# Attention row-max broadcast staged through DRAM, with score pairs placed earlier in the TensorE step plans

A Trainium2 kernel in raw Bass, reviewed for correctness before it was run.

## The reference

~~~python
import numpy as np
import jax
import jax.numpy as jnp
def _softmax(x, axis=-1):
    return jax.nn.softmax(x, axis=axis)
def _gelu(x):
    return jax.nn.gelu(x, approximate=True)
def _silu(x):
    return jax.nn.silu(x)
def _sigmoid(x):
    return jax.nn.sigmoid(x)
def _layernorm(x, axis=-1, eps=1e-05):
    m = jnp.mean(x, axis=axis, keepdims=True)
    v = jnp.var(x, axis=axis, keepdims=True)
    return (x - m) / jnp.sqrt(v + eps)
def _scatter_add(tgt, idx, src, axis=0):
    return tgt.at[idx].add(src)
def _segment_sum(src, seg, n):
    return jax.ops.segment_sum(src, seg, n)
kernel_name = 'mk_adj_resnorm_d4_adj_r2_b09a2d'
def setup_inputs(seed: int=0):
    np.random.seed(seed)
    _w = jnp.asarray
    def _rec_inputs():
        import jax
        import jax.numpy as jnp
        _gk = jax.random.key(seed)
        x = -0.003407 + 1.001 * jax.random.normal(jax.random.fold_in(_gk, 1), (1354, 128), jnp.float32)
        _a = jax.random.bernoulli(jax.random.fold_in(_gk, 2), 0.0014771, (1354, 1354))
        _a = jnp.logical_or(_a, jnp.swapaxes(_a, -1, -2))
        _a = jnp.logical_or(_a, jnp.eye(1354, dtype=bool))
        _af = _a.astype(jnp.float32)
        _af = _af * jax.random.uniform(jax.random.fold_in(_gk, 3), (1354, 1354), jnp.float32, 0.05, 5.06092)
        adj = _af
        return (x, adj)
    x, adj = _rec_inputs()
    def _L0_gnn_setup():
        import jax, jax.numpy as jnp
        import numpy as np
        N = 512
        D = 128
        H = 8
        key = jax.random.key(seed)
        ks = jax.random.split(key, 7)
        s = (D * H) ** (-0.5)
        return {'x': jax.random.normal(ks[0], (N, D), dtype=jnp.float32), 'spatial_encoding': jax.random.normal(ks[1], (N, N), dtype=jnp.float32), 'edge_encoding': jax.random.normal(ks[2], (N, N), dtype=jnp.float32), 'Wq': jax.random.normal(ks[3], (D * H, D), dtype=jnp.float32) * s, 'Wk': jax.random.normal(ks[4], (D * H, D), dtype=jnp.float32) * s, 'Wv': jax.random.normal(ks[5], (D * H, D), dtype=jnp.float32) * s, 'Wo': jax.random.normal(ks[6], (D, D * H), dtype=jnp.float32) * s}
    _L0_gnn_all = _L0_gnn_setup()
    _L0_gnn_in = {k: v for k, v in _L0_gnn_all.items() if k in ('Wq', 'Wk', 'Wv', 'Wo')}
    del _L0_gnn_all
    def _L1_gnn_setup():
        import jax, jax.numpy as jnp
        import numpy as np
        N = 8192
        U = 128
        AVG_DEGREE = 32
        key = jax.random.key(seed)
        kx, ka, kw = jax.random.split(key, 3)
        x = jax.random.normal(kx, (N, U), dtype=jnp.float32)
        adj = (jax.random.uniform(ka, (N, N)) < AVG_DEGREE / N).astype(jnp.float32)
        W = jax.random.normal(kw, (U, U), dtype=jnp.float32) * 0.05
        b = jnp.zeros((U,), dtype=jnp.float32)
        return {'x': x, 'adj': adj, 'W': W, 'b': b}
    _L1_gnn_all = _L1_gnn_setup()
    _L1_gnn_in = {k: v for k, v in _L1_gnn_all.items() if k in ('W', 'b')}
    del _L1_gnn_all
    def _L2_gnn_setup():
        import jax, jax.numpy as jnp
        import numpy as np
        N, F, UNITS = (8192, 128, 128)
        key = jax.random.key(seed)
        k1, k2, k3 = jax.random.split(key, 3)
        features = jax.random.normal(k1, (N, F), dtype=jnp.float32)
        A = jax.random.uniform(k2, (N, N), dtype=jnp.float32)
        kernel = jax.random.normal(k3, (F, UNITS), dtype=jnp.float32) * (1.0 / np.sqrt(F))
        bias = jnp.zeros((UNITS,), dtype=jnp.float32)
        return {'features': features, 'A': A, 'kernel': kernel, 'bias': bias}
    _L2_gnn_all = _L2_gnn_setup()
    _L2_gnn_in = {k: v for k, v in _L2_gnn_all.items() if k in ('kernel', 'bias')}
    del _L2_gnn_all
    def _L3_gnn_setup():
        import jax, jax.numpy as jnp
        import numpy as np
        NEG_SLOPE = 0.01
        N_U, N_V = (4096, 4096)
        U_F, V_F = (128, 128)
        HIDS = [128, 128]
        NUM_ROUNDS = 3
        def _glorot(key, fan_in, fan_out):
            lim = np.sqrt(6.0 / (fan_in + fan_out)).astype(np.float32)
            return jax.random.uniform(key, (fan_in, fan_out), jnp.float32, -lim, lim)
        def _mlp(x, W1, b1, W2, b2, W3, b3):
            a = jax.nn.leaky_relu
            x = a(x @ W1 + b1, NEG_SLOPE)
            x = a(x @ W2 + b2, NEG_SLOPE)
            return a(x @ W3 + b3, NEG_SLOPE)
        key = jax.random.key(seed)
        ks = jax.random.split(key, 12)
        inp = {'u_node_feats': jax.random.normal(ks[0], (N_U, U_F), jnp.float32), 'v_node_feats': jax.random.normal(ks[1], (N_V, V_F), jnp.float32), 'uv_adj_mat': jax.random.uniform(ks[2], (N_V, N_U), jnp.float32), 'vu_adj_mat': jax.random.uniform(ks[3], (N_U, N_V), jnp.float32)}
        dims_uv = [U_F] + HIDS + [V_F]
        dims_vu = [V_F] + HIDS + [U_F]
        k = 4
        for tag, dims in (('uv', dims_uv), ('vu', dims_vu)):
            for i in range(3):
                inp[f'{tag}_W{i + 1}'] = _glorot(ks[k], dims[i], dims[i + 1])
                k += 1
                inp[f'{tag}_b{i + 1}'] = jnp.zeros((dims[i + 1],), jnp.float32)
        return inp
    _L3_gnn_all = _L3_gnn_setup()
    _L3_gnn_in = {k: v for k, v in _L3_gnn_all.items() if k in ('v_node_feats', 'uv_W1', 'uv_b1', 'uv_W2', 'uv_b2', 'uv_W3', 'uv_b3', 'vu_W1', 'vu_b1', 'vu_W2', 'vu_b2', 'vu_W3', 'vu_b3')}
    del _L3_gnn_all
    return {'x': x, 'adj': adj, 'L0_gnn_Wq': _L0_gnn_in['Wq'], 'L0_gnn_Wk': _L0_gnn_in['Wk'], 'L0_gnn_Wv': _L0_gnn_in['Wv'], 'L0_gnn_Wo': _L0_gnn_in['Wo'], 'L1_gnn_W': _L1_gnn_in['W'], 'L1_gnn_b': _L1_gnn_in['b'], 'L2_gnn_kernel': _L2_gnn_in['kernel'], 'L2_gnn_bias': _L2_gnn_in['bias'], 'L3_gnn_v_node_feats': _L3_gnn_in['v_node_feats'], 'L3_gnn_uv_W1': _L3_gnn_in['uv_W1'], 'L3_gnn_uv_b1': _L3_gnn_in['uv_b1'], 'L3_gnn_uv_W2': _L3_gnn_in['uv_W2'], 'L3_gnn_uv_b2': _L3_gnn_in['uv_b2'], 'L3_gnn_uv_W3': _L3_gnn_in['uv_W3'], 'L3_gnn_uv_b3': _L3_gnn_in['uv_b3'], 'L3_gnn_vu_W1': _L3_gnn_in['vu_W1'], 'L3_gnn_vu_b1': _L3_gnn_in['vu_b1'], 'L3_gnn_vu_W2': _L3_gnn_in['vu_W2'], 'L3_gnn_vu_b2': _L3_gnn_in['vu_b2'], 'L3_gnn_vu_W3': _L3_gnn_in['vu_W3'], 'L3_gnn_vu_b3': _L3_gnn_in['vu_b3']}
def reference(x, adj, L0_gnn_Wq, L0_gnn_Wk, L0_gnn_Wv, L0_gnn_Wo, L1_gnn_W, L1_gnn_b, L2_gnn_kernel, L2_gnn_bias, L3_gnn_v_node_feats, L3_gnn_uv_W1, L3_gnn_uv_b1, L3_gnn_uv_W2, L3_gnn_uv_b2, L3_gnn_uv_W3, L3_gnn_uv_b3, L3_gnn_vu_W1, L3_gnn_vu_b1, L3_gnn_vu_W2, L3_gnn_vu_b2, L3_gnn_vu_W3, L3_gnn_vu_b3):
    import jax
    import jax.numpy as jnp
    def _L0_gnn_ref(x, spatial_encoding, edge_encoding, Wq, Wk, Wv, Wo):
        import jax, jax.numpy as jnp
        import numpy as np
        N = 512
        D = 128
        H = 8
        n, d = x.shape
        h = Wq.shape[0] // d
        scale = d ** (-0.5)
        q = (x @ Wq.T).reshape(d, n, h)
        k = (x @ Wk.T).reshape(d, n, h)
        v = (x @ Wv.T).reshape(d, n, h)
        a = jnp.einsum('dnh,dmh->dnm', q, k) * scale
        a = a + spatial_encoding + edge_encoding
        a = jax.nn.softmax(a, axis=2)
        out = jnp.einsum('dnm,dmh->dnh', a, v)
        out = out.reshape(n, h * d)
        return out @ Wo.T
    def _L1_gnn_ref(x, adj, W, b):
        import jax, jax.numpy as jnp
        import numpy as np
        N = 8192
        U = 128
        AVG_DEGREE = 32
        adj = jax.lax.stop_gradient(adj)
        neigh1 = adj @ x
        x1 = jax.nn.swish(neigh1 @ W + b)
        neigh2 = adj @ x1
        x2 = jax.nn.swish(neigh2 @ W + b)
        return x2
    def _L2_gnn_ref(features, A, kernel, bias):
        import jax, jax.numpy as jnp
        import numpy as np
        N, F, UNITS = (8192, 128, 128)
        agg = jnp.matmul(A, features)
        out = jnp.matmul(agg, kernel) + bias
        return jax.nn.relu(out)
    def _L3_gnn_ref(u_node_feats, v_node_feats, uv_adj_mat, vu_adj_mat, uv_W1, uv_b1, uv_W2, uv_b2, uv_W3, uv_b3, vu_W1, vu_b1, vu_W2, vu_b2, vu_W3, vu_b3):
        import jax, jax.numpy as jnp
        import numpy as np
        NEG_SLOPE = 0.01
        N_U, N_V = (4096, 4096)
        U_F, V_F = (128, 128)
        HIDS = [128, 128]
        NUM_ROUNDS = 3
        def _glorot(key, fan_in, fan_out):
            lim = np.sqrt(6.0 / (fan_in + fan_out)).astype(np.float32)
            return jax.random.uniform(key, (fan_in, fan_out), jnp.float32, -lim, lim)
        def _mlp(x, W1, b1, W2, b2, W3, b3):
            a = jax.nn.leaky_relu
            x = a(x @ W1 + b1, NEG_SLOPE)
            x = a(x @ W2 + b2, NEG_SLOPE)
            return a(x @ W3 + b3, NEG_SLOPE)
        u, v = (u_node_feats, v_node_feats)
        for _ in range(NUM_ROUNDS):
            v = _mlp(uv_adj_mat @ u, uv_W1, uv_b1, uv_W2, uv_b2, uv_W3, uv_b3)
            u = _mlp(vu_adj_mat @ v, vu_W1, vu_b1, vu_W2, vu_b2, vu_W3, vu_b3)
        return v
    x = _layernorm(x + _L0_gnn_ref(x, adj, adj, L0_gnn_Wq, L0_gnn_Wk, L0_gnn_Wv, L0_gnn_Wo), axis=-1)
    x = _layernorm(x + _L1_gnn_ref(x, adj, L1_gnn_W, L1_gnn_b), axis=-1)
    x = _layernorm(x + _L2_gnn_ref(x, adj, L2_gnn_kernel, L2_gnn_bias), axis=-1)
    x = _layernorm(x + _L3_gnn_ref(x, L3_gnn_v_node_feats, adj, adj, L3_gnn_uv_W1, L3_gnn_uv_b1, L3_gnn_uv_W2, L3_gnn_uv_b2, L3_gnn_uv_W3, L3_gnn_uv_b3, L3_gnn_vu_W1, L3_gnn_vu_b1, L3_gnn_vu_W2, L3_gnn_vu_b2, L3_gnn_vu_W3, L3_gnn_vu_b3), axis=-1)
    return x
_drawn_inputs = setup_inputs
def setup_inputs(seed=0):
    import zlib
    import numpy as np
    out = dict(_drawn_inputs(seed))
    spreads = {'L1_gnn_b': (0.0, 0.285),
     'L2_gnn_bias': (0.0, 0.8),
     'L3_gnn_uv_b1': (0.0, 0.8),
     'L3_gnn_uv_b2': (0.0, 0.617),
     'L3_gnn_uv_b3': (0.0, 0.469),
     'L3_gnn_vu_b1': (0.0, 2.0),
     'L3_gnn_vu_b2': (0.0, 2.0),
     'L3_gnn_vu_b3': (0.0, 0.8)}
    factors = {'L0_gnn_Wq': 8.0, 'L0_gnn_Wk': 8.0}
    for name, (base, spread) in spreads.items():
        noise = np.random.default_rng([zlib.crc32(name.encode()), seed]).standard_normal(out[name].shape)
        drawn = base * np.exp(spread * noise) if base else spread * noise
        out[name] = jnp.asarray(drawn.astype(out[name].dtype))
    for name, factor in factors.items():
        out[name] = (out[name] * factor).astype(out[name].dtype)
    return out
~~~

## The kernel before

This version passed the check below.

Parts that the change does not touch are left out, as marked.

~~~python
from contextlib import ExitStack
import concourse.bass as bass
from concourse import mybir
F32 = mybir.dt.float32
BF16 = mybir.dt.bfloat16
ALU = mybir.AluOpType
ACT = mybir.ActivationFunctionType
AX = mybir.AxisListType
N = 1354
D = 128
H = 8
P = 128
T = -(-N // P)
NPAD = T * P
KROWS = -(-N // T)
NKEYS = [KROWS if t < N - T * (KROWS - 1) else KROWS - 1 for t in range(T)]
RP = [min(P, N - P * i) for i in range(T)]
G = N * D
SCALE = float(D) ** -0.5
EPS = 1e-5
HG = 4
NG = D // HG
CW = [452, 452, 450]
C0 = [0, 452, 904]
MW = 452
M0 = [0, 451, 902]
NC = len(CW)
STEPS = NC * T
PAIRS = HG * T * NC // 2
BATCHES = [(0, 4), (4, 4), (8, T - 8)]
SLOTS = PAIRS + len(BATCHES)
PARTS = 3
SROWS = PARTS * PARTS * H
ZROWS = 96
MAXROWS = ZROWS + PARTS
ALLROWS = MAXROWS + PARTS
V1 = H + 1
RING = 6
LAG = 4
ACT_LEAD = RING
DVE_LEAD = RING
AHEAD = 17
ADD, MUL, PE = "a", "m", "p"
KIND = "mammamammammammamammammammamammam"
assert len(KIND) == STEPS
A_PAIRS, P_PAIRS = 0, 4
STEP_PAIRS = {ADD: A_PAIRS, PE: P_PAIRS}
_fixed = sum(STEP_PAIRS.get(x, 0) for x in KIND)
_rest = PAIRS - _fixed
_muls = KIND.count(MUL)
PAIRS_IN = []
for _s, _k in enumerate(KIND):
    _m = KIND[:_s].count(MUL)
    PAIRS_IN.append(STEP_PAIRS[_k] if _k != MUL else (_m + 1) * _rest // _muls - _m * _rest // _muls)
PASS_PAIRS = [PAIRS_IN[(w - AHEAD) % STEPS] for w in range(STEPS)]
PAIR_FROM = [sum(PASS_PAIRS[:w]) for w in range(STEPS + 1)]
BATCH_END = [next(w for w in range(STEPS) if 2 * PAIR_FROM[w] >= (i + n) * HG * NC) for i, n in BATCHES[:-1]] + [STEPS]
ADDS = KIND.count(ADD)
EXPS = STEPS - ADDS
MULS = KIND.count(MUL)
A_PLANS = ["0123V", "01P23V", "0P12P3V"]
M_PLANS = ["0123V", "01P23V", "0P12P3V", "0P1P2P3V", "0P1P2P3PV"]
P_PLANS = ["0123V", "01P23V", "0P12P3V", "0P1P2P3V", "0P1P2P3PV"]
PLANS = {ADD: A_PLANS, MUL: M_PLANS, PE: P_PLANS}
def slot_of(z):
    g, w = divmod(z, STEPS)
    return 0 if z == 0 else SLOTS * g + PAIR_FROM[w] + sum(w > e for e in [0] + BATCH_END[:-1]) - 1
def batch_before(z):
    g, w = divmod(z, STEPS)
    if z and w == 0:
        return len(BATCHES) * g - 1
    return len(BATCHES) * g + BATCH_END.index(w) if w in BATCH_END else None
def plan(u, maxing):
    p = 9
    items = []
    for x in PLANS[kind(u)][PAIRS_IN[u % STEPS]]:
        if x != "P":
            items.append(x)
        elif maxing:
            p += 1
            items.append(p)
    return items
def adds_before(u):
    return u // STEPS * ADDS + KIND[: u % STEPS].count(ADD)
def muls_before(u):
    return u // STEPS * MULS + KIND[: u % STEPS].count(MUL)
def exps_before(u):
    return u // STEPS * (STEPS - ADDS) + (u % STEPS - KIND[: u % STEPS].count(ADD))
def slot(u):
    return u % (2 * STEPS) % RING
def last_user(u):
    return next(v for v in range(u - 1, u - 2 * RING - 1, -1) if slot(v) == slot(u))
def kind(u):
    return KIND[u % STEPS]
UV, VU = (2, 3, 4), (5, 6, 7)
PROPS = [("x", (0,), "silu"), ("out", (0,), "silu"), ("x", (1,), "relu"),
         ("x", UV, "leaky"), ("out", VU, "leaky"), ("out", UV, "leaky"), ("out", VU, "leaky"), ("out", UV, "leaky")]
NORM_AFTER = {1: 1, 2: 2, 7: 3}
def wave(layers):
    return [(st, c - st) for c in range(NC + layers) for st in range(layers + 1) if 0 <= c - st < NC]
def build(nc, x, adj, wqkv, wo, weights, biases, out):
    ctx = ExitStack()
    with ctx:
        def sem(name):
            return ctx.enter_context(nc.semaphore(name))
        def sb(name, shape, dt):
            return ctx.enter_context(nc.sbuf_tensor(name, shape, dt))
        qk_parts = nc.dram_tensor("qk_parts", [2, PARTS, H, G], BF16, kind="Internal").ap()
        v_rows = nc.dram_tensor("v_rows", [G * V1], F32, kind="Internal").ap()
        x_cols = nc.dram_tensor("x_cols", [D, N], F32, kind="Internal").ap()
        att = nc.dram_tensor("att", [V1, G], F32, kind="Internal").ap()
        adjT = sb("adjT", [P, T, N], F32)
        ident = sb("ident", [P, P], F32)
        ident2 = sb("ident2", [P, P], F32)
        v_sb = sb("v_sb", [P, 2, HG, T * V1], F32)
        o_sb = sb("o_sb", [P, 2, 452], F32)
        maxes = sb("maxes", [P, 2 * PAIRS], F32)
        negmax = sb("negmax", [P, P], F32)
        rowrem = sb("rowrem", [16, P], F32)
        rowparts = sb("rowparts", [16, len(BATCHES), PARTS, P], BF16)
        biasrow = sb("biasrow", [PARTS, NPAD], BF16)
        ones3 = sb("ones3", [PARTS, KROWS], BF16)
        epst = sb("epst", [P, 1], F32)
        avg = sb("avg", [P, P], F32)
        EBSZ = MULS * 452
        QSZ, KSZ = 2 * HG * NPAD // 2, 2 * HG * N // 2
        RSZ = RING * HG * 452
        arena = sb("arena", [P, EBSZ + QSZ + KSZ + RSZ], F32)
        EB0, Q0, K0, R0 = 0, EBSZ, EBSZ + QSZ, EBSZ + QSZ + KSZ
        def carve(at, shape, rows=P, dt=F32):
            size = 1
            for n in shape:
                size *= n
            words = size if dt == F32 else size // 2
            v = arena[0:rows, at:at + words]
            if dt != F32:
                v = v.bitcast(dt)
            if len(shape) == 1:
                return v
            names = "abcd"[: len(shape)]
            return v.rearrange(f"p ({' '.join(names)}) -> p {' '.join(names)}",
                               **{k: n for k, n in zip(names, shape)})
        ebias = carve(EB0, [MULS, 452])
        q_sb = carve(Q0, [2, HG, NPAD], P, BF16)
        k_sb = carve(K0, [2, HG, N], P, BF16)
        ring = carve(R0, [RING, HG, 452])
        x_nat = carve(EB0, [T, D])
        wT = carve(EB0 + T * D, [3, 1024])
        rem = [carve(EB0 + T * D + 3072 + 1024 * i, [1024]) for i in range(2)]
        assert T * D + 3072 + 2048 <= EBSZ
        w_nat = carve(R0, [3, H, D])
        parts = [carve(R0 + 3072 + 1536 * i, [PARTS, 1024], P, BF16) for i in range(2)]
        v_out = [carve(R0 + 6144, [P, V1]), carve(EB0 + T * D + 5120, [P, V1])]
        xT0 = carve(R0 + 6144 + P * V1, [NPAD])
        adj_nat = [carve(R0 + NPAD * i, [NPAD]) for i in range(2)]
# ... lines 156 to 159 left out
        rsum = [carve(at + P * i, [P]) for i in range(2)]; at += 2 * P
        z_sb = carve(at, [N]); at += N
        mid = [carve(at + N * i, [N]) for i in range(2)]; at += 2 * N
        leak = carve(at, [N]); at += N
        out_sb = carve(at, [NPAD]); at += NPAD
        cen = carve(at, [N]); at += N
        sq = carve(at, [N]); at += N
        nat = carve(at, [T, D]); at += T * D
        xT = carve(at, [NPAD]); at += NPAD
        wo_nat = carve(at, [D * H]); at += D * H
        woT = carve(at, [H, D]); at += H * D
        wts = carve(at, [8, D]); at += 8 * D
        bia = carve(at, [8]); at += 8
        assert at <= EBSZ + QSZ + KSZ + RSZ
        ps = ctx.enter_context(nc.psum_tensor("ps", [P, 8, 512], F32))
        ST_BANK, PV_BANK = 4, 7
        s_ident = sem("s_ident")
        w_loaded = [sem(f"w_loaded{i}") for i in range(3)]
        x_loaded = sem("x_loaded")
        small_loaded = sem("small_loaded")
        fill = sem("fill")
        wt_ready = sem("wt_ready")
        wt_read = sem("wt_read")
        proj_ready = sem("proj_ready")
        proj_read = sem("proj_read")
        rem1_ready = sem("rem1_ready")
        part2_ready = sem("part2_ready")
        part3_ready = sem("part3_ready")
        parts_stored = [sem(f"parts_stored{i}") for i in range(2)]
        v_stored = [sem(f"v_stored{i}") for i in range(2)]
        adj_loaded = [sem(f"adj_loaded{i}") for i in range(2)]
        adjt_ready = sem("adjt_ready")
        adjt_read = sem("adjt_read")
        bmax_ready = sem("bmax_ready")
        brow_ready = sem("brow_ready")
        brow_step = sem("brow_step")
        brow_copied = sem("brow_copied")
        bb_ready = sem("bb_ready")
        eb_sum = sem("eb_sum")
        eb_ready = sem("eb_ready")
        pv_clear = sem("pv_clear")
        qk_loaded = [sem(f"qk_loaded{i}") for i in range(2)]
        v_loaded = [sem(f"v_loaded{i}") for i in range(2)]
        maxrow_loaded = [sem(f"maxrow_loaded{i}") for i in range(len(BATCHES))]
        s_ready = sem("s_ready")
        s_read = sem("s_read")
        negmax_ready = sem("negmax_ready")
        split_step = sem("split_step")
        st_ready = sem("st_ready")
        exps_done = sem("exps_done")
        adds_done = sem("adds_done")
        sbexp_done = sem("sbexp_done")
        mults_done = sem("mults_done")
        pv_done = sem("pv_done")
        o_copied = sem("o_copied")
        o_stored = [sem(f"o_stored{i}") for i in range(2)]
        xt_stored = sem("xt_stored")
        xt_loaded = sem("xt_loaded")
        wo_loaded = sem("wo_loaded")
        wot_ready = sem("wot_ready")
        wot_read = sem("wot_read")
        on_loaded = [sem(f"on_loaded{i}") for i in range(3)]
        rsum_ready = sem("rsum_ready")
        on_ready = sem("on_ready")
        ot_ready = sem("ot_ready")
        ot_read = sem("ot_read")
        y_ready = sem("y_ready")
        z_ready = sem("z_ready")
        mean_ready = sem("mean_ready")
        cen_ready = sem("cen_ready")
        sq_ready = sem("sq_ready")
        var_ready = sem("var_ready")
        std_ready = sem("std_ready")
        inv_ready = sem("inv_ready")
        x_ready = sem("x_ready")
        nat_ready = sem("nat_ready")
        nat_read = sem("nat_read")
        agg_ready = sem("agg_ready")
        agg_read = sem("agg_read")
        dense_ready = sem("dense_ready")
        act_done = sem("act_done")
        leaky_done = sem("leaky_done")
        out_stored = sem("out_stored")
        block = ctx.enter_context(nc.Block())
        N_ADJ = 3
        TB = [(0, 4), (4, 4), (8, T - 8)]
        @block.sync
        def _(sp):
            sp.dma_start(w_nat[:, 0, :, :], wqkv[0].rearrange("(j h) c -> j h c", h=H)).then_inc(w_loaded[0], 16)
# ... lines 249 to 251 left out
                sp.dma_start(w_nat[:, w, :, :], wqkv[w].rearrange("(j h) c -> j h c", h=H)).then_inc(w_loaded[w], 16)
            def load_adj(i):
                if i == 0:
                    sp.wait_ge(wt_ready, 9)
                    sp.wait_ge(wt_read, 9)
                    sp.dma_start(x_cols, xT0[:, 0:N]).then_inc(xt_stored, 16)
                if i >= 2:
                    sp.wait_ge(adjt_ready, N_ADJ * (i - 1))
                    sp.wait_ge(bmax_ready, i - 1)
                sp.dma_start(adj_nat[i % 2][0:RP[i], 0:N], adj[P * i:P * i + RP[i], :]).then_inc(adj_loaded[i % 2], 16)
            for i in range(2):
                load_adj(i)
            for i in range(T):
                r = RP[i]
                for w in range(2):
                    e = 2 * i + w
                    sp.wait_ge(part3_ready, e + 1)
                    for k in range(PARTS):
                        sp.dma_start(qk_parts[w, k, :, P * P * i:P * P * i + r * P].rearrange("h (r j) -> r h j", j=P),
                                     parts[e % 2][0:r, k, :].rearrange("p (h j) -> p h j", h=H)).then_inc(parts_stored[e % 2], 16)
                sp.wait_ge(proj_read, 3 * i + 3)
                sp.dma_start(v_rows[P * P * V1 * i:P * V1 * (P * i + r)].rearrange("(r j) -> r j", j=P * V1),
                             v_out[i % 2][0:r, :, :].rearrange("p j h -> p (j h)")).then_inc(v_stored[i % 2], 16)
            for i in range(2):
                sp.wait_ge(parts_stored[i], 48 * T)
                sp.wait_ge(v_stored[i], 16 * len(range(i, T, 2)))
            def load_qk(g, par):
                for b in range(PARTS):
                    sp.dma_start(q_sb[24 * b:24 * b + 24, par, :, 0:N],
                                 qk_parts[0].rearrange("k h g -> (k h) g")[:, bass.ds(g * (HG * N), HG * N)]
                                 .rearrange("r (a n) -> r a n", a=HG)).then_inc(qk_loaded[par], 16)
                    for a in range(PARTS):
                        sp.dma_start(k_sb[24 * b + 8 * a:24 * b + 8 * a + 8, par, :, :].rearrange("r a n -> r (a n)"),
                                     qk_parts[1, b, :, bass.ds(g * (HG * N), HG * N)]).then_inc(qk_loaded[par], 16)
            def load_v(g, par):
                src = v_rows[bass.ds(g * (HG * N * V1), HG * N * V1)].rearrange("(a m) -> a m", a=HG)
                full = (KROWS - 1) * T * V1
                sp.dma_start(v_sb[0:KROWS - 1, par, :, :],
                             src[:, 0:full].rearrange("a (p x) -> p a x", x=T * V1)).then_inc(v_loaded[par], 16)
                sp.dma_start(v_sb[KROWS - 1:KROWS, par, :, 0:V1], src[:, full:full + V1].rearrange("(o a) x -> o a x", o=1)).then_inc(v_loaded[par], 16)
            def maxrows(it, beta):
                gbase, b = divmod(beta, len(BATCHES))
                i0, n = BATCHES[b]
                sp.wait_ge(split_step, it * (6 * len(BATCHES)) + (3 * beta + 3))
                for k in range(PARTS):
                    for a in range(HG):
                        row = q_sb[ZROWS + k:ZROWS + k + 1, gbase % 2, a, P * i0:P * (i0 + n)]
                        sp.dma_start(row.rearrange("o (i j) -> o i j", j=P),
                                     rowparts[a * n:(a + 1) * n, b, k, :]).then_inc(maxrow_loaded[b], 16)
            def store(g, q, c, cnt):
                sp.wait_ge(o_copied, cnt + 1)
                for a in range(HG):
                    sp.dma_start(att[:, bass.ds(g * (HG * N) + (a * N + C0[c]), CW[c])],
                                 o_sb[32 * a:32 * a + V1, q % 2, 0:CW[c]]).then_inc(o_stored[q % 2], 16)
            sp.wait_ge(fill, 4)
            load_qk(0, 0)
            load_qk(1, 1)
            load_v(0, 0)
            load_v(1, 1)
            for i in range(2, T):
                load_adj(i)
            sp.wait_ge(brow_step, 4)
            for k in range(PARTS):
                sp.dma_start(biasrow[k:k + 1, :].rearrange("o (i j) -> o i j", j=P), rowparts[0:T, 0, k, :]).then_inc(brow_copied, 16)
                for par in range(2):
                    for a in range(HG):
                        sp.dma_start(q_sb[MAXROWS + k:MAXROWS + k + 1, par, a, :].rearrange("o (i j) -> o i j", j=P),
                                     rowparts[0:T, 0, k, :]).then_inc(brow_copied, 16)
            maxrows(0, 0)
            def group(it, par, more_qk, more_max):
                g = it * 2 + par
                for c in range(NC - 1):
                    maxrows(it, 3 * par + c + 1)
                    store(g, NC * par + c, c, it * (2 * NC) + (NC * par + c + 1))
                if more_max:
                    maxrows(it, 3 * par + 3)
                if more_qk:
                    sp.wait_ge(st_ready, it * (2 * HG * STEPS) + HG * STEPS * (par + 1))
                    load_qk(g + 2, par)
                store(g, NC * par + 2, 2, it * (2 * NC) + (NC * par + 3))
                if more_qk:
                    sp.wait_ge(pv_done, it * (2 * STEPS) + STEPS * (par + 1))
                    load_v(g + 2, par)
            with sp.Fori(0, NG // 2 - 1) as it:
                group(it, 0, True, True)
                group(it, 1, True, True)
            group(NG // 2 - 1, 0, False, True)
            group(NG // 2 - 1, 1, False, False)
            for i in range(2):
                sp.wait_ge(o_stored[i], 64 * (NG // 2) * NC + 16)
            sp.wait_ge(xt_stored, 16)
            sp.dma_start(wo_nat, wo).then_inc(wo_loaded, 16)
            for i in range(T):
# ... lines 345 to 349 left out
            for n in range(8):
                sp.dma_start(wts[:, n, :], weights[n]).then_inc(small_loaded, 16)
                sp.dma_start(bia[:, n:n + 1], biases[n].rearrange("(d o) -> d o", o=1)).then_inc(small_loaded, 16)
            sp.wait_ge(nat_read, NC * (len(PROPS) + 1))
            full = (KROWS - 1) * T
            sp.dma_start(out[0:full, :].rearrange("(p t) d -> p t d", t=T), nat[0:KROWS - 1, :, :]).then_inc(out_stored, 16)
# ... lines 356 to 358 left out
        def _(pool):
# ... lines 360 to 374 left out
            with pool.Fori(0, NG // 2) as it:
                for u in range(2 * STEPS):
                    if kind(u) == MUL:
                        mults(it, u)
        @block.scalar
        def _(act):
# ... lines 381 to 410 left out
            for i in range(T):
                for b, (t0, nt) in enumerate(TB):
                    n = N_ADJ * i + b
                    act.wait_ge(adjt_ready, n + 1)
# ... lines 415 to 417 left out
            for m in range(MULS):
                act.wait_ge(eb_sum, m + 1)
                s = [s for s in range(STEPS) if kind(s) == MUL][m]
                e = ebias[0:NKEYS[s % T], m, 0:CW[s // T]]
                nc.scalar.activation(e, e, ACT.Exp).then_inc(eb_ready, 1)
            def exps(it, u):
                c, t = divmod(u % STEPS, T)
                if kind(u) == ADD:
                    return
                if last_user(u) >= 0 or not isinstance(it, int) or it > 0:
# ... lines 428 to 433 left out
            def sbexps(it, u):
                if kind(u) != ADD:
                    return
                c, t = divmod(u % STEPS, T)
# ... lines 438 to 483 left out
            def naturals(k, rows):
                for b, (t0, nt) in enumerate(TB):
                    n = NC * k + b
                    act.wait_ge(nat_ready, n + 1)
# ... lines 488 to 491 left out
            dense = 0
            for k, (src, layers, fn) in enumerate(PROPS):
                naturals(k, None)
                for st, c in wave(len(layers)):
                    cs = slice(C0[c], C0[c] + CW[c])
                    if st == 0:
# ... lines 498 to 508 left out
                if k in NORM_AFTER:
                    norm(NORM_AFTER[k])
            naturals(len(PROPS), None)
        @block.vector
        def _(dve):
# ... lines 514 to 522 left out
            nc.vector.memset(ones3[:], 1.0).then_inc(fill, 1)
            nc.vector.memset(q_sb[0:64, :, :, N:NPAD], 0.0)
            nc.vector.memset(q_sb[64:96, :, :, :], 0.0).then_inc(fill, 1)
            nc.vector.memset(k_sb[64:96, :, :, :], 0.0)
            nc.vector.memset(k_sb[96:128, :, :, :], 1.0).then_inc(fill, 1)
            nc.vector.memset(v_sb[:], 0.0).then_inc(fill, 1)
            for i in range(2):
                nc.vector.memset(o_sb[:, i, :], 0.0).then_inc(o_stored[i], 16)
            for b in range(len(BATCHES)):
                nc.vector.memset(rowparts[:, b, :, :], 0.0).then_inc(maxrow_loaded[b], 16)
            dve.wait_ge(wt_ready, 9)
            for i in range(2):
# ... lines 535 to 549 left out
                dve.wait_ge(adj_loaded[i % 2], 16 * (i // 2 + 1))
                nc.vector.tensor_reduce(negmax[0:RP[i], i:i + 1], adj_nat[i % 2][0:RP[i], 0:N], op=ALU.max,
                                        axis=AX.X, negate=True).then_inc(bmax_ready, 1)
            dve.wait_ge(brow_ready, 1)
            nc.vector.tensor_scalar(rowparts[0:T, 0, 0, :], ps[0:T, 6, 0:P], 2.0, None, ALU.mult).then_inc(brow_step, 1)
            dve.wait_ge(brow_step, 1)
            nc.vector.scalar_tensor_tensor(out=rowrem[0:T, :], in0=ps[0:T, 6, 0:P], scalar=2.0, in1=rowparts[0:T, 0, 0, :],
                                           op0=ALU.mult, op1=ALU.subtract).then_inc(brow_step, 1)
            dve.wait_ge(brow_step, 2)
            nc.vector.tensor_copy(rowparts[0:T, 0, 1, :], rowrem[0:T, :]).then_inc(brow_step, 1)
            dve.wait_ge(brow_step, 3)
            nc.vector.tensor_tensor(rowparts[0:T, 0, 2, :], rowrem[0:T, :], rowparts[0:T, 0, 1, :], ALU.subtract).then_inc(brow_step, 1)
            dve.wait_ge(v_stored[1], 16 * len(range(1, T, 2)))
            dve.wait_ge(adjt_read, N_ADJ * T)
            for m, s in enumerate(s for s in range(STEPS) if kind(s) == MUL):
                c, t = divmod(s, T)
                dve.wait_ge(bb_ready, c + 1)
                nc.vector.scalar_tensor_tensor(out=ebias[0:NKEYS[t], m, 0:CW[c]], in0=adjT[0:NKEYS[t], t, C0[c]:C0[c] + CW[c]],
                                               scalar=2.0, in1=ps[0:NKEYS[t], c, 0:CW[c]], op0=ALU.mult,
                                               op1=ALU.add).then_inc(eb_sum, 1)
            nc.vector.memset(ps[:, PV_BANK, :], 0.0).then_inc(o_copied, 1)
            def max_pair(it, z, p):
                sl = slot_of(z) + p
                col = 2 * (PAIR_FROM[z % STEPS] + p)
                dve.wait_ge(s_ready, it * (2 * SLOTS) + (sl + 1))
                nc.vector.tensor_reduce(maxes[:, col:col + 2], ps[:, 2 * (sl % 2):2 * (sl % 2) + 2, 0:MW], op=ALU.max,
                                        axis=AX.X).then_inc(s_read, 1)
            def batch_max(it, z):
                beta = batch_before(z + 1)
                if beta is None:
                    return
                i0, n = BATCHES[beta % 3]
                dve.wait_ge(s_read, it * (2 * SLOTS) + (slot_of(z) + PASS_PAIRS[z % STEPS]))
                nc.vector.tensor_reduce(negmax[:, 0:HG * n].rearrange("p (a i) -> p i a", i=n),
                                        maxes[:, HG * NC * i0:HG * NC * (i0 + n)].rearrange("p (i a c) -> p i a c", a=HG, c=NC),
                                        op=ALU.max, axis=AX.X, negate=True).then_inc(negmax_ready, 1)
            def split_max(it, z, sl):
                beta = batch_before(z)
                gbase, b = divmod(beta, len(BATCHES))
                n = HG * BATCHES[b][1]
                src = ps[0:n, 2 * (sl % 2), 0:P]
                dve.wait_ge(s_ready, it * (2 * SLOTS) + (sl + 1))
                if isinstance(it, int) and it == 0 and beta == 0:
                    dve.wait_ge(brow_copied, 16 * PARTS * (1 + 2 * HG))
                dve.wait_ge(maxrow_loaded[b], it * 384 + (192 * gbase + 16))
                nc.vector.tensor_copy(rowparts[0:n, b, 0, :], src).then_inc(split_step, 1)
                dve.wait_ge(split_step, it * (6 * len(BATCHES)) + (3 * beta + 1))
                nc.vector.tensor_tensor(rowrem[0:n, :], src, rowparts[0:n, b, 0, :], ALU.subtract).then_inc(s_read, 1)
                dve.wait_ge(s_read, it * (2 * SLOTS) + (sl + 1))
                nc.vector.tensor_copy(rowparts[0:n, b, 1, :], rowrem[0:n, :]).then_inc(split_step, 1)
                dve.wait_ge(split_step, it * (6 * len(BATCHES)) + (3 * beta + 2))
                nc.vector.tensor_tensor(rowparts[0:n, b, 2, :], rowrem[0:n, :], rowparts[0:n, b, 1, :],
                                        ALU.subtract).then_inc(split_step, 1)
            def add_bias(it, u, a):
                c, t = divmod(u % STEPS, T)
                if a == 0 and (last_user(u) >= 0 or not isinstance(it, int) or it > 0):
                    dve.wait_ge(pv_done, it * (2 * STEPS) + (last_user(u) + 1))
                j = HG * u + a
                dve.wait_ge(st_ready, it * (2 * HG * STEPS) + (j + 1))
                nc.vector.scalar_tensor_tensor(
                    out=ring[0:NKEYS[t], slot(u), a, 0:CW[c]], in0=adjT[0:NKEYS[t], t, C0[c]:C0[c] + CW[c]],
                    scalar=2.0, in1=ps[0:NKEYS[t], ST_BANK + j % 3, 0:CW[c]], op0=ALU.mult,
                    op1=ALU.add).then_inc(adds_done, 1)
            def step(it, u, maxing, scoring=True):
                z = u + AHEAD
                for x in plan(u, maxing) if scoring else [p + 10 for p in range(PASS_PAIRS[z % STEPS])]:
                    if not isinstance(x, str):
                        max_pair(it, z, x - 10)
                    elif x != "V" and kind(u) == ADD:
                        add_bias(it, u, int(x))
                if maxing:
                    batch_max(it, z)
                if batch_before(z) is not None and (maxing or z == 2 * STEPS):
                    split_max(it, z, slot_of(z) + (PASS_PAIRS[z % STEPS] if maxing else 0))
            for u in range(-AHEAD, 0):
                step(0, u, True, False)
            for u in range(DVE_LEAD):
                step(0, u, True)
            with dve.Fori(0, NG // 2 - 1) as it:
                for xx in range(2 * STEPS):
                    step(it, xx + DVE_LEAD, True)
            for u in range(DVE_LEAD, 2 * STEPS):
                step(NG // 2 - 1, u, u + AHEAD < 2 * STEPS)
            for i in range(T):
                r = RP[i]
                dve.wait_ge(on_loaded[i % 3], 16 * (i // 3 + 1))
                o = o_nat[i % 3]
                if i >= 2:
                    dve.wait_ge(on_ready, i - 1)
# ... lines 639 to 668 left out
            lk = 0
            for k, (src, layers, fn) in enumerate(PROPS):
                for st, c in wave(len(layers)):
                    if st == 0:
                        continue
                    dense += 1
                    if fn == "leaky":
                        cs = slice(C0[c], C0[c] + CW[c])
                        dst = out_sb if st == len(layers) else mid[st - 1]
                        dve.wait_ge(act_done, dense)
                        nc.vector.scalar_tensor_tensor(out=dst[:, cs], in0=leak[:, cs], scalar=0.01, in1=leak[:, cs],
# ... lines 680 to 687 left out
        def _(pe):
# ... lines 689 to 717 left out
            for i in range(T):
                pe.wait_ge(adj_loaded[i % 2], 16 * (i // 2 + 1))
                if i == 0:
                    pe.wait_ge(fill, 7)
                cols = adj_nat[i % 2][0:RP[i], 0:T * KROWS].rearrange("p (m t) -> p t m", t=T)
                for b, (t0, nt) in enumerate(TB):
                    n = N_ADJ * i + b
                    if n >= 6:
                        pe.wait_ge(adjt_read, n - 5)
                    for t in range(t0, t0 + nt):
                        last = nc.tensor.transpose(ps[0:KROWS, n % 6, P * (t - t0):P * (t - t0) + RP[i]], cols[:, t, :],
                                                   ident[0:RP[i], 0:RP[i]])
                    last.then_inc(adjt_ready, 1)
            pe.wait_ge(bmax_ready, T)
            nc.tensor.transpose(ps[:, 6, 0:P], negmax[:], ident[:]).then_inc(brow_ready, 1)
            pe.wait_ge(brow_copied, 16 * PARTS * (1 + 2 * HG))
            pe.wait_ge(adjt_read, N_ADJ * T)
            for c in range(NC):
                nc.tensor.matmul(ps[0:KROWS, c, 0:CW[c]], ones3[:], biasrow[:, C0[c]:C0[c] + CW[c]], start=True,
                                 stop=True).then_inc(bb_ready, 1)
            def score_pair(it, z, p):
                gbase, w = divmod(z, STEPS)
                par = gbase % 2
                sl = slot_of(z) + p
                if not (isinstance(it, int) and it == 0 and sl < 2):
                    pe.wait_ge(s_read, it * (2 * SLOTS) + (sl - 1))
                if PAIR_FROM[w] + p == 0:
                    pe.wait_ge(qk_loaded[par], it * 192 + 192 * (gbase // 2 + 1))
                for e in range(2):
                    i, rest = divmod(2 * (PAIR_FROM[w] + p) + e, HG * NC)
                    a, c = divmod(rest, NC)
                    last = nc.tensor.matmul(ps[:, 2 * (sl % 2) + e, 0:MW], q_sb[0:ZROWS, par, a, P * i:P * i + P],
                                            k_sb[0:ZROWS, par, a, M0[c]:M0[c] + MW], start=True, stop=True)
                last.then_inc(s_ready, 1)
            def turn_max(it, z, sl):
                pe.wait_ge(s_read, it * (2 * SLOTS) + (sl - 1))
                pe.wait_ge(negmax_ready, it * (2 * len(BATCHES)) + (batch_before(z) + 1))
                nc.tensor.transpose(ps[:, 2 * (sl % 2), 0:P], negmax[:], ident[:]).then_inc(s_ready, 1)
            def scores(it, u, a):
                s = u % STEPS
                par = u // STEPS % 2
                c, t = divmod(s, T)
                rows = MAXROWS if kind(u) == MUL else ALLROWS
                if t == 0 and a == 0:
                    pe.wait_ge(maxrow_loaded[c], it * 384 + (192 * (u // STEPS + 1) + 16))
                j = HG * u + a
                jb = j - 3
                if jb >= 0 or not isinstance(it, int) or it > 0:
                    ub = jb // HG
                    if kind(ub) != ADD:
                        pe.wait_ge(exps_done, it * (2 * HG * EXPS) + (HG * exps_before(ub) + jb % HG + 1))
                    else:
                        pe.wait_ge(adds_done, it * (2 * HG * ADDS) + (HG * adds_before(ub) + jb % HG + 1))
                bank = ps[0:NKEYS[t], ST_BANK + j % 3, 0:CW[c]]
                last = nc.tensor.matmul(bank, k_sb[0:rows, par, a, t:t + T * (NKEYS[t] - 1) + 1:T],
                                        q_sb[0:rows, par, a, C0[c]:C0[c] + CW[c]], start=True, stop=kind(u) != PE)
                if kind(u) == PE:
                    last = nc.tensor.matmul(bank, ident2[0:NKEYS[t], 0:NKEYS[t]], adjT[0:NKEYS[t], t, C0[c]:C0[c] + CW[c]],
                                            start=False, stop=True)
                last.then_inc(st_ready, 1)
            def values(it, u):
                s = u % STEPS
                par = u // STEPS % 2
                c, t = divmod(s, T)
                if kind(u) == MUL:
                    pe.wait_ge(mults_done, it * (2 * MULS) + (muls_before(u) + 1))
                elif kind(u) == PE:
                    pe.wait_ge(exps_done, it * (2 * HG * EXPS) + HG * (exps_before(u) + 1))
                else:
                    pe.wait_ge(sbexp_done, it * (2 * ADDS) + (adds_before(u) + 1))
                if s == 0:
                    pe.wait_ge(v_loaded[par], it * 32 + 32)
                if t == 0:
                    pe.wait_ge(o_copied, it * (2 * NC) + (u // T + 1))
                r = NKEYS[t]
                for a in range(HG):
                    last = nc.tensor.matmul(ps[32 * a:32 * a + V1, PV_BANK, 0:CW[c]], v_sb[0:r, par, a, V1 * t:V1 * t + V1],
                                            ring[0:r, slot(u), a, 0:CW[c]], start=(t == 0), stop=(t == T - 1))
                last.then_inc(pv_done, 1)
            def step(it, u, maxing, scoring, with_values):
                z = u + AHEAD
                for x in plan(u, maxing):
                    if not isinstance(x, str):
                        score_pair(it, z, x - 10)
                    elif x == "V":
                        if with_values:
                            values(it, u - LAG)
                    elif scoring:
                        scores(it, u, int(x))
# ... lines 807 to 857 left out
            def naturals(k, src):
                cols = src[:, 0:T * KROWS].rearrange("p (m t) -> p t m", t=T)
                for b, (t0, nt) in enumerate(TB):
                    for t in range(t0, t0 + nt):
                        last = nc.tensor.transpose(ps[0:KROWS, 5 + b, P * (t - t0):P * (t - t0) + D], cols[:, t, :], ident[:])
# ... lines 863 to 866 left out
            norms = 1
            for k, (src, layers, fn) in enumerate(PROPS):
                if src == "x":
                    pe.wait_ge(x_ready, NC * norms)
# ... lines 871 to 874 left out
                naturals(k, xT if src == "x" else out_sb)
                for st, c in wave(len(layers)):
                    cs = slice(C0[c], C0[c] + CW[c])
                    if st == 0:
# ... lines 879 to 901 left out
            pe.wait_ge(x_ready, NC * norms)
            naturals(len(PROPS), xT)
def dense_index(k, st, c):
    before = sum(NC * len(layers) for _, layers, _ in PROPS[:k])
    order = [x for x in wave(len(PROPS[k][1])) if x[0]]
    return before + order.index((st, c))
def lk_before(dense):
    n = 0
    total = 0
    for _, layers, fn in PROPS:
        size = NC * len(layers)
        take = min(size, max(0, dense - total))
        if fn == "leaky":
# ... lines 915 to 917 left out
_WEIGHTS = ["L1_gnn_W", "L2_gnn_kernel"] + [f"L3_gnn_{d}_W{i}" for d in ("uv", "vu") for i in (1, 2, 3)]
_BIASES = ["L1_gnn_b", "L2_gnn_bias"] + [f"L3_gnn_{d}_b{i}" for d in ("uv", "vu") for i in (1, 2, 3)]
def kernel(**inputs):
# ... lines 921 to 925 left out
    def arg(name):
        a = np.ascontiguousarray(inputs[name])
        arrays["in_" + name] = a
        return nc.dram_tensor("in_" + name, a.shape, mybir.dt.from_np(a.dtype), kind="ExternalInput").ap()
# ... lines 930 to 934 left out
    out = nc.dram_tensor("out", (N, D), F32, kind="ExternalOutput").ap()
# ... lines 936 to 939 left out
~~~

## The change

The three bf16 parts of each batch's row maxima have to move from `rowparts` into rows 96 to 98 of `q_sb`. Twelve small DMAs per batch become two: one store into a DRAM buffer `max_rows[b]`, then one load that places all three parts for all four heads of the group. The `maxrow_loaded` counts shrink from 192 to 16 per batch to match, and a new `maxrow_stored` orders the load after the store. The `M_PLANS` strings also move score pairs earlier in a multiply step, so VectorE gets its max work sooner.

~~~diff
--- before.py
+++ after.py
@@ -58,9 +58,9 @@
 ADDS = KIND.count(ADD)
 EXPS = STEPS - ADDS
 MULS = KIND.count(MUL)
 A_PLANS = ["0123V", "01P23V", "0P12P3V"]
-M_PLANS = ["0123V", "01P23V", "0P12P3V", "0P1P2P3V", "0P1P2P3PV"]
+M_PLANS = ["0123V", "0P123V", "P01P23V", "P01P2P3V", "P0P1P2P3V"]
 P_PLANS = ["0123V", "01P23V", "0P12P3V", "0P1P2P3V", "0P1P2P3PV"]
 PLANS = {ADD: A_PLANS, MUL: M_PLANS, PE: P_PLANS}
 def slot_of(z):
     g, w = divmod(z, STEPS)
@@ -107,8 +107,10 @@
             return ctx.enter_context(nc.sbuf_tensor(name, shape, dt))
         qk_parts = nc.dram_tensor("qk_parts", [2, PARTS, H, G], BF16, kind="Internal").ap()
         v_rows = nc.dram_tensor("v_rows", [G * V1], F32, kind="Internal").ap()
         x_cols = nc.dram_tensor("x_cols", [D, N], F32, kind="Internal").ap()
+        max_rows = [nc.dram_tensor(f"max_rows{b}", [PARTS, HG * n, P], BF16, kind="Internal").ap()
+                    for b, (_, n) in enumerate(BATCHES)]
         att = nc.dram_tensor("att", [V1, G], F32, kind="Internal").ap()
         adjT = sb("adjT", [P, T, N], F32)
         ident = sb("ident", [P, P], F32)
         ident2 = sb("ident2", [P, P], F32)
@@ -200,8 +202,9 @@
         pv_clear = sem("pv_clear")
         qk_loaded = [sem(f"qk_loaded{i}") for i in range(2)]
         v_loaded = [sem(f"v_loaded{i}") for i in range(2)]
         maxrow_loaded = [sem(f"maxrow_loaded{i}") for i in range(len(BATCHES))]
+        maxrow_stored = sem("maxrow_stored")
         s_ready = sem("s_ready")
         s_read = sem("s_read")
         negmax_ready = sem("negmax_ready")
         split_step = sem("split_step")
@@ -292,13 +295,12 @@
             def maxrows(it, beta):
                 gbase, b = divmod(beta, len(BATCHES))
                 i0, n = BATCHES[b]
                 sp.wait_ge(split_step, it * (6 * len(BATCHES)) + (3 * beta + 3))
-                for k in range(PARTS):
-                    for a in range(HG):
-                        row = q_sb[ZROWS + k:ZROWS + k + 1, gbase % 2, a, P * i0:P * (i0 + n)]
-                        sp.dma_start(row.rearrange("o (i j) -> o i j", j=P),
-                                     rowparts[a * n:(a + 1) * n, b, k, :]).then_inc(maxrow_loaded[b], 16)
+                sp.dma_start(max_rows[b].rearrange("k x j -> x k j"), rowparts[0:HG * n, b, :, :]).then_inc(maxrow_stored, 16)
+                sp.wait_ge(maxrow_stored, it * (32 * len(BATCHES)) + 16 * (beta + 1))
+                sp.dma_start(q_sb[ZROWS:MAXROWS, gbase % 2, :, P * i0:P * (i0 + n)],
+                             max_rows[b].rearrange("k (a i) j -> k a (i j)", a=HG)).then_inc(maxrow_loaded[b], 16)
             def store(g, q, c, cnt):
                 sp.wait_ge(o_copied, cnt + 1)
                 for a in range(HG):
                     sp.dma_start(att[:, bass.ds(g * (HG * N) + (a * N + C0[c]), CW[c])],
@@ -590,9 +592,9 @@
                 src = ps[0:n, 2 * (sl % 2), 0:P]
                 dve.wait_ge(s_ready, it * (2 * SLOTS) + (sl + 1))
                 if isinstance(it, int) and it == 0 and beta == 0:
                     dve.wait_ge(brow_copied, 16 * PARTS * (1 + 2 * HG))
-                dve.wait_ge(maxrow_loaded[b], it * 384 + (192 * gbase + 16))
+                dve.wait_ge(maxrow_loaded[b], it * 32 + (16 * gbase + 16))
                 nc.vector.tensor_copy(rowparts[0:n, b, 0, :], src).then_inc(split_step, 1)
                 dve.wait_ge(split_step, it * (6 * len(BATCHES)) + (3 * beta + 1))
                 nc.vector.tensor_tensor(rowrem[0:n, :], src, rowparts[0:n, b, 0, :], ALU.subtract).then_inc(s_read, 1)
                 dve.wait_ge(s_read, it * (2 * SLOTS) + (sl + 1))
@@ -758,9 +760,9 @@
                 par = u // STEPS % 2
                 c, t = divmod(s, T)
                 rows = MAXROWS if kind(u) == MUL else ALLROWS
                 if t == 0 and a == 0:
-                    pe.wait_ge(maxrow_loaded[c], it * 384 + (192 * (u // STEPS + 1) + 16))
+                    pe.wait_ge(maxrow_loaded[c], it * 32 + (16 * (u // STEPS + 1) + 16))
                 j = HG * u + a
                 jb = j - 3
                 if jb >= 0 or not isinstance(it, int) or it > 0:
                     ub = jb // HG
~~~

## The check

The check is the build for the chip, then a run in the instruction-level simulator with its race detector on. The run must end, and the outputs must be finite and agree with the reference within bounds. The ways it can end:

A. it passes
B. a data race: two accesses to the same memory (SBUF, PSUM or DRAM) that nothing orders, a PSUM bank conflict among them
C. a semaphore race: a wait that different increments can meet, or an increment or clear that is not ordered with a wait and can change what the wait sees
D. deadlock or hang: instructions wait on each other for ever, whether the build finds the cycle, the simulator stops, or the run times out
E. NaN or inf turns up in an output or on the way
F. wrong values: finite, but they differ from the reference by more than the check allows
G. a read of memory that was never written or still holds another tile's data, or an access out of bounds
H. the build refuses the kernel: no space, an operand or instruction that the hardware rules do not allow, or a check of the builder such as low-precision accumulation
I. the chip stops the program with an error

## The review, before the run

**Layout of the bounce.** `batch_max` writes negmax column `a*n + i`, so after the transpose row `a*n + i` of `rowparts` holds head a, tile i.
- The store `"k x j -> x k j"` matches `rowparts[0:HG * n, b, :, :]`, of shape [4n, 3, 128].
- The load `"k (a i) j -> k a (i j)"` gives [3, 4, 128n]. The target `q_sb[ZROWS:MAXROWS, gbase % 2, :, P * i0:P * (i0 + n)]` has the same shape.
- For batch 2, n = 3, and the columns are 1024 to 1408 = NPAD, so the access stays in bounds.
- All dtypes are bf16, partitions come from dim 0 on the SBUF side, and the last dim is contiguous.
- Every byte of `max_rows[b]` is written before it is read.

**DRAM write then read.** `sp.wait_ge(maxrow_stored, it * 96 + 16 * (beta + 1))` stands between the two DMAs. SP issues beta 0 first, then betas 1 to 6 per loop trip. The store of (it, beta) is number 6·it + beta + 1, which is exactly the count awaited. Beta 6 of trip 0 waits for 112 and beta 1 of trip 1 for 128. Only one store is ever in flight, so no other increment can meet the wait.

**Reuse of `max_rows[b]` and `rowparts`.** The next store to batch b waits for `split_step`. The first split instruction of that batch comes after `dve.wait_ge(maxrow_loaded[b], it * 32 + (16 * gbase + 16))`. For group G = 2·it + gbase this is 16 + 16G: the initial memset plus G loads. The previous load has therefore finished reading DRAM. The previous store has finished reading `rowparts`, since SP waited for it before issuing that load.

**PE wait.** Group G needs 16 + 16(G+1), and the code has `it * 32 + (16 * (u // STEPS + 1) + 16)`. Batch 0 gets 1 + 30 + 1 = 32 loads; batches 1 and 2 get 32 each. The last PE wait asks for 528 and 528 arrive. One load per batch semaphore is in flight at a time.

**`q_sb` while in use.** Loads touch partitions 96–98. `score_pair` reads 0–95, so it is disjoint. The chunk 0 scores read columns 0–451 while batch 1 lands in 512–1023. The chunk 1 scores read 452–903 while batch 2 lands in 1024–1407. The other parity is free, because `turn_max` follows the older group's scores on PE. The merged load now strides over the four heads, so its address span encloses columns that PE is reading. The bytes do not overlap; only a checker working on bounding spans would object. The `att` stores already interleave strided spans without waits between heads, and they passed.

**Plan order.** There are 21 multiply steps and 66 pairs, so each multiply step has 3 or 4 pairs. `"P01P2P3V"` has three P, `"P0P1P2P3V"` has four, and both keep 0–3 and V in order. Pair slot numbers are unchanged. VectorE's order in a multiply step is also unchanged, since it runs no `add_bias` there.

**Deadlock.** A pair at step u waits for slot sl−2. VectorE work before that slot consists of adds from steps before u, whose scores PE has already issued, and older pairs and turns. Ring reuse needs values of u−7 for an add at u−1, and PE issues these at step u−3. After the first group, a turn slot read also needs the previous group's load. The earlier `qk_loaded` wait depends on scores of two groups before. No cycle appears.

SP's extra wait only delays its stream. Batch 0 turns about five steps before its first use, batch 1 about three, batch 2 six.

**PSUM and numerics.** Pair banks 0–3, score banks 4–6 and PV bank 7 keep their waits. The arithmetic is the same.

**Least trust.** The merged strided load into `q_sb` beside live score reads comes first. Next are the omitted PE loop lines, which would matter only if they held an old-scale count or placed `turn_max` ahead of the pairs.

Chances: A 88%, B 4%, C 1%, D 3%, E 0.5%, F 1.5%, G 0.5%, H 1.4%, I 0.1%.

Forecast: A.

## The result

The version passed the check.

## An earlier try

An earlier version of this change was refused by the build:

~~~text
ValueError: I-261: neuron-cc cannot compile the DMA traced at kernel.py:298. Its destination access pattern on arena is [[1408, 4], [128, 4], [1, 128]] ([step, count] in elements, after Bass reshaped it to match the other side), starting at element 6045480. Dim 0 has a step of 1408, but dim 0 on SB visits partitions, which are 62776 elements apart in this tensor. To stay inside one partition, make that partition dim 0 with a count of 1 and put the steps in later dims, for example tile[p : p + 1, :].rearrange("o (a b) -> o a b", b=...). To visit several partitions, step a multiple of 62776 elements, or issue one DMA for each step of dim 0.
  line 935, in kernel: r = run_bass_kernel_spmd(nc, [arrays], core_ids=[0])
~~~

From that version to this one:

~~~diff
--- before.py
+++ after.py
@@ -53,19 +53,19 @@
     _m = KIND[:_s].count(MUL)
     PAIRS_IN.append(STEP_PAIRS[_k] if _k != MUL else (_m + 1) * _rest // _muls - _m * _rest // _muls)
 PASS_PAIRS = [PAIRS_IN[(w - AHEAD) % STEPS] for w in range(STEPS)]
 PAIR_FROM = [sum(PASS_PAIRS[:w]) for w in range(STEPS + 1)]
 BATCH_END = [next(w for w in range(STEPS) if 2 * PAIR_FROM[w] >= (i + n) * HG * NC) for i, n in BATCHES[:-1]] + [STEPS]
 ADDS = KIND.count(ADD)
 EXPS = STEPS - ADDS
 MULS = KIND.count(MUL)
 A_PLANS = ["0123V", "01P23V", "0P12P3V"]
-M_PLANS = ["0123V", "01P23V", "0P12P3V", "0P1P2P3V", "0P1P2P3PV"]
+M_PLANS = ["0123V", "0P123V", "P01P23V", "P01P2P3V", "P0P1P2P3V"]
 P_PLANS = ["0123V", "01P23V", "0P12P3V", "0P1P2P3V", "0P1P2P3PV"]
 PLANS = {ADD: A_PLANS, MUL: M_PLANS, PE: P_PLANS}
 def slot_of(z):
     g, w = divmod(z, STEPS)
     return 0 if z == 0 else SLOTS * g + PAIR_FROM[w] + sum(w > e for e in [0] + BATCH_END[:-1]) - 1
 def batch_before(z):
     g, w = divmod(z, STEPS)
     if z and w == 0:
         return len(BATCHES) * g - 1
@@ -102,18 +102,20 @@
     ctx = ExitStack()
     with ctx:
         def sem(name):
             return ctx.enter_context(nc.semaphore(name))
         def sb(name, shape, dt):
             return ctx.enter_context(nc.sbuf_tensor(name, shape, dt))
         qk_parts = nc.dram_tensor("qk_parts", [2, PARTS, H, G], BF16, kind="Internal").ap()
         v_rows = nc.dram_tensor("v_rows", [G * V1], F32, kind="Internal").ap()
         x_cols = nc.dram_tensor("x_cols", [D, N], F32, kind="Internal").ap()
+        max_rows = [nc.dram_tensor(f"max_rows{b}", [PARTS, HG * n, P], BF16, kind="Internal").ap()
+                    for b, (_, n) in enumerate(BATCHES)]
         att = nc.dram_tensor("att", [V1, G], F32, kind="Internal").ap()
         adjT = sb("adjT", [P, T, N], F32)
         ident = sb("ident", [P, P], F32)
         ident2 = sb("ident2", [P, P], F32)
         v_sb = sb("v_sb", [P, 2, HG, T * V1], F32)
         o_sb = sb("o_sb", [P, 2, 452], F32)
         maxes = sb("maxes", [P, 2 * PAIRS], F32)
         negmax = sb("negmax", [P, P], F32)
         rowrem = sb("rowrem", [16, P], F32)
@@ -195,18 +197,19 @@
         brow_step = sem("brow_step")
         brow_copied = sem("brow_copied")
         bb_ready = sem("bb_ready")
         eb_sum = sem("eb_sum")
         eb_ready = sem("eb_ready")
         pv_clear = sem("pv_clear")
         qk_loaded = [sem(f"qk_loaded{i}") for i in range(2)]
         v_loaded = [sem(f"v_loaded{i}") for i in range(2)]
         maxrow_loaded = [sem(f"maxrow_loaded{i}") for i in range(len(BATCHES))]
+        maxrow_stored = sem("maxrow_stored")
         s_ready = sem("s_ready")
         s_read = sem("s_read")
         negmax_ready = sem("negmax_ready")
         split_step = sem("split_step")
         st_ready = sem("st_ready")
         exps_done = sem("exps_done")
         adds_done = sem("adds_done")
         sbexp_done = sem("sbexp_done")
         mults_done = sem("mults_done")
@@ -287,21 +290,22 @@
                 src = v_rows[bass.ds(g * (HG * N * V1), HG * N * V1)].rearrange("(a m) -> a m", a=HG)
                 full = (KROWS - 1) * T * V1
                 sp.dma_start(v_sb[0:KROWS - 1, par, :, :],
                              src[:, 0:full].rearrange("a (p x) -> p a x", x=T * V1)).then_inc(v_loaded[par], 16)
                 sp.dma_start(v_sb[KROWS - 1:KROWS, par, :, 0:V1], src[:, full:full + V1].rearrange("(o a) x -> o a x", o=1)).then_inc(v_loaded[par], 16)
             def maxrows(it, beta):
                 gbase, b = divmod(beta, len(BATCHES))
                 i0, n = BATCHES[b]
                 sp.wait_ge(split_step, it * (6 * len(BATCHES)) + (3 * beta + 3))
-                for k in range(PARTS):
-                    row = q_sb[ZROWS + k, gbase % 2, :, P * i0:P * (i0 + n)]
-                    sp.dma_start(row.rearrange("a (i j) -> a i j", j=P), rowparts[0:HG * n, b, k, :]).then_inc(maxrow_loaded[b], 16)
+                sp.dma_start(max_rows[b].rearrange("k x j -> x k j"), rowparts[0:HG * n, b, :, :]).then_inc(maxrow_stored, 16)
+                sp.wait_ge(maxrow_stored, it * (32 * len(BATCHES)) + 16 * (beta + 1))
+                sp.dma_start(q_sb[ZROWS:MAXROWS, gbase % 2, :, P * i0:P * (i0 + n)],
+                             max_rows[b].rearrange("k (a i) j -> k a (i j)", a=HG)).then_inc(maxrow_loaded[b], 16)
             def store(g, q, c, cnt):
                 sp.wait_ge(o_copied, cnt + 1)
                 for a in range(HG):
                     sp.dma_start(att[:, bass.ds(g * (HG * N) + (a * N + C0[c]), CW[c])],
                                  o_sb[32 * a:32 * a + V1, q % 2, 0:CW[c]]).then_inc(o_stored[q % 2], 16)
             sp.wait_ge(fill, 4)
             load_qk(0, 0)
             load_qk(1, 1)
             load_v(0, 0)
@@ -583,19 +587,19 @@
                                         op=ALU.max, axis=AX.X, negate=True).then_inc(negmax_ready, 1)
             def split_max(it, z, sl):
                 beta = batch_before(z)
                 gbase, b = divmod(beta, len(BATCHES))
                 n = HG * BATCHES[b][1]
                 src = ps[0:n, 2 * (sl % 2), 0:P]
                 dve.wait_ge(s_ready, it * (2 * SLOTS) + (sl + 1))
                 if isinstance(it, int) and it == 0 and beta == 0:
                     dve.wait_ge(brow_copied, 16 * PARTS * (1 + 2 * HG))
-                dve.wait_ge(maxrow_loaded[b], it * 96 + (48 * gbase + 16))
+                dve.wait_ge(maxrow_loaded[b], it * 32 + (16 * gbase + 16))
                 nc.vector.tensor_copy(rowparts[0:n, b, 0, :], src).then_inc(split_step, 1)
                 dve.wait_ge(split_step, it * (6 * len(BATCHES)) + (3 * beta + 1))
                 nc.vector.tensor_tensor(rowrem[0:n, :], src, rowparts[0:n, b, 0, :], ALU.subtract).then_inc(s_read, 1)
                 dve.wait_ge(s_read, it * (2 * SLOTS) + (sl + 1))
                 nc.vector.tensor_copy(rowparts[0:n, b, 1, :], rowrem[0:n, :]).then_inc(split_step, 1)
                 dve.wait_ge(split_step, it * (6 * len(BATCHES)) + (3 * beta + 2))
                 nc.vector.tensor_tensor(rowparts[0:n, b, 2, :], rowrem[0:n, :], rowparts[0:n, b, 1, :],
                                         ALU.subtract).then_inc(split_step, 1)
             def add_bias(it, u, a):
@@ -751,19 +755,19 @@
                 pe.wait_ge(s_read, it * (2 * SLOTS) + (sl - 1))
                 pe.wait_ge(negmax_ready, it * (2 * len(BATCHES)) + (batch_before(z) + 1))
                 nc.tensor.transpose(ps[:, 2 * (sl % 2), 0:P], negmax[:], ident[:]).then_inc(s_ready, 1)
             def scores(it, u, a):
                 s = u % STEPS
                 par = u // STEPS % 2
                 c, t = divmod(s, T)
                 rows = MAXROWS if kind(u) == MUL else ALLROWS
                 if t == 0 and a == 0:
-                    pe.wait_ge(maxrow_loaded[c], it * 96 + (48 * (u // STEPS + 1) + 16))
+                    pe.wait_ge(maxrow_loaded[c], it * 32 + (16 * (u // STEPS + 1) + 16))
                 j = HG * u + a
                 jb = j - 3
                 if jb >= 0 or not isinstance(it, int) or it > 0:
                     ub = jb // HG
                     if kind(ub) != ADD:
                         pe.wait_ge(exps_done, it * (2 * HG * EXPS) + (HG * exps_before(ub) + jb % HG + 1))
                     else:
                         pe.wait_ge(adds_done, it * (2 * HG * ADDS) + (HG * adds_before(ub) + jb % HG + 1))
                 bank = ps[0:NKEYS[t], ST_BANK + j % 3, 0:CW[c]]
~~~

## Which parts matter

Each of these was run through the same check:

- the change without its part at lines 296 to 300 (from `for k in range(PARTS):`) of the kernel before: failed with a semaphore race ("SemaphoreRace: PE (I-5424) waits for semaphore $134 maxrow_loaded0 >= 32, which can be met by SP (I-261) (incremented it to 32) and also by SP (I-272) (incremented it to 208): on hardware the wait may pass after either.")
- the change without its part at lines 594 to 594 (from `dve.wait_ge(maxrow_loaded[b], it * 384 + (192 * gbase + 16))`) of the kernel before: deadlocked ("DeadlockException: Deadlock detected! / simulate(): machine quiescent with 12 timeline(s) still parked — deadlock: /   core 0 I-1521: parked on SemWait { wait: SyncWait { sync_type: semaphore, id: 142, ant_name: Some("st_ready"), wait_mode: sem_ge_reg, wait_value: None, wait_reg: Some("Activation_tmp_1518") }, receive_overhead_ns: 8 }")
- the change without its part at lines 762 to 762 (from `pe.wait_ge(maxrow_loaded[c], it * 384 + (192 * (u // STEPS + 1) + 16))`) of the kernel before: deadlocked ("DeadlockException: Deadlock detected! / simulate(): machine quiescent with 65 timeline(s) still parked — deadlock: /   core 0 I-1153: parked on SemWait { wait: SyncWait { sync_type: semaphore, id: 142, ant_name: Some("st_ready"), wait_mode: sem_ge_imm, wait_value: Some(1), wait_reg: None }, receive_overhead_ns: 8 }")

## Why

**The SBUF destination of the load.** `q_sb[ZROWS:MAXROWS, gbase % 2, :, P * i0:P * (i0 + n)]` keeps the partition as dim 0: three partitions, then four heads, then 128·n columns. The earlier try wrote `q_sb[ZROWS + k, gbase % 2, :, P * i0:P * (i0 + n)]`. The integer index drops the partition dim, so the head stride of 1408 became dim 0 and the build refused it. The numbers fit. The refused start element 6045480 equals 96·62776 + 18984, which is partition 96 plus the 2·21·452 bf16 elements of `ebias` that precede `q_sb`. The slice form passed.

**The DRAM write and read.** The store into `max_rows[b]` and the load from it are both issued by SP. Between them stands `sp.wait_ge(maxrow_stored, it * (32 * len(BATCHES)) + 16 * (beta + 1))`. SP runs beta 0 before the loop, betas 1 to 6 in each trip, and betas 1 to 5 after it with `it` = 15. The store of beta in trip `it` is therefore number 6·it + beta + 1, and 16 times that is the count awaited. Because of this wait only one store is in flight, so no other increment can meet it. A wait one batch too small would have let the load read old or unwritten rows (not run).

**Reuse of `max_rows[b]` and `rowparts`.** VectorE starts the next split of batch b only after `dve.wait_ge(maxrow_loaded[b], it * 32 + (16 * gbase + 16))`. That load has read `max_rows[b]`, and it was issued after its store had finished reading `rowparts`. The next store of batch b waits for all three `split_step` increments of that next split. Both buffers are thus free when rewritten.

**The counts on `maxrow_loaded`.** The memset of `rowparts` gives 16, and each group's load adds 16. PE asks for `it * 32 + (16 * (u // STEPS + 1) + 16)`, that is 32 for group 0 and 528 for group 31. Thirty-two loads plus the memset supply 528. The producer and the two waits must change together, and the runs with a part left out show each half.
- Without the new `maxrows`, twelve DMAs increment the semaphore for one batch. The wait for 32 "can be met by SP (I-261) (incremented it to 32) and also by SP (I-272) (incremented it to 208)". It could pass after the first of the twelve loads.
- Without the VectorE change, VectorE reaches beta 3 and asks for 192 + 16 = 208 when only 32 arrive. SP's next load on that semaphore comes after the `split_step` increments of the same split, which lie behind the stalled wait.
- Without the PE change, PE asks for 208 at its first score, `t == 0 and a == 0` of step 0. SP's second load of batch 0 needs the split of beta 3, which needs score pairs that PE issues later. A waiter for `st_ready` 1 stays parked, as reported.

**Score reads beside the load.** The load touches partitions 96 to 98; score pairs read `q_sb[0:ZROWS, ...]`. The transposed scores do read those partitions, but at other columns or the other parity. While chunk 0 reads columns 0 to 451, batch 1 lands in 512 to 1023. While chunk 1 reads 452 to 903, batch 2 lands in 1024 to 1407. The load's span across the four heads encloses columns being read, but its bytes do not, and the race detector accepted it.

**The plans.** Every entry of `M_PLANS` keeps its number of P, so pair and slot numbers do not move. In the printed code only PE's order of pairs against scores changes, and the passing run shows that order does not deadlock.

Not settled: no run removes the `maxrow_stored` wait alone or the new `M_PLANS` alone. The order of the DRAM pair therefore rests on reading the code and on the passing run.

## On a chip

The Trainium skill, on the page "DMA: Bandwidth & Descriptors", says that a shared queue does not order a DMA's read after an earlier DMA's write, and that only the full completion count shows the data has landed; the code waits for that full count. Whether two larger DMAs with a wait between them beat twelve small ones on a chip rests on nothing shown, and no run on a chip was made.

## The review in hindsight

The forecast of A was right. The step that decided it was the counting: "Beta 6 of trip 0 waits for 112 and beta 1 of trip 1 for 128", with the 528 asked and supplied on `maxrow_loaded`. "One load per batch semaphore is in flight at a time" is the property that the small counts rely on: the run with the old twelve DMAs lost it while the waits counted 16 per batch, and that gave the semaphore race. The kernel before also had twelve in flight, with waits for all of them, and passed.

The remark that partitions come from dim 0 on the SBUF side was also the right check, since the earlier try was refused exactly there. It was given half a line, without saying that the slice `ZROWS:MAXROWS` is what keeps that dim.

One argument is thin. "The `att` stores already interleave strided spans without waits between heads, and they passed" compares writes to DRAM with a DMA write beside TensorE reads of SBUF. The disjointness of columns, parities and partitions, which the review had worked out just before, shows that no byte is shared; that the checker does not object to the enclosing span is shown by the passing run.

## What to carry to other kernels

When several DMAs are merged into one, recompute every wait on their semaphore in the same change: here a left-over large count deadlocked, and a small count with the old many DMAs could be met by the first of them. For an SBUF operand of a DMA, check that the partition is still dim 0: a one-row or many-row slice keeps it, while an integer index on the partition drops it, and here the head stride then became dim 0 and the build refused it. A bounce through DRAM needs the store complete before the load, here by a wait for the store's full count, and, where the buffer is reused, the next store ordered after the load, here by a chain back from the load to the next store; check also that the awaited count cannot be met by another DMA's increment in place of the store's.
